# A change to a kernel

A Trainium2 kernel in raw Bass. Each change is traced through the code before it is run; then its result is given, and at the end why.

## The inputs

From the reference program:

~~~python
kernel_name = 'mk_vit_tower_cls_d2_tok_img256_r4_427aee'
~~~

The reference program's inputs, by name, type and shape:

~~~text
x: float32 [4, 3, 64, 64]
cls_tok: float32 [1, 1, 64]
L0_tok_ln1_g: float32 [192]
L0_tok_ln1_b: float32 [192]
L0_tok_W1: float32 [192, 64]
L0_tok_b1: float32 [64]
L0_tok_ln2_g: float32 [64]
L0_tok_ln2_b: float32 [64]
L0_tok_Wp1: float32 [64, 64]
L0_tok_bp1: float32 [64]
L0_tok_lnp_g: float32 [64]
L0_tok_lnp_b: float32 [64]
L0_tok_Wp2: float32 [64, 64]
L0_tok_bp2: float32 [64]
L0_attn_log_lambda_real: float32 [64]
L0_attn_lambda_imag: float32 [64]
L0_attn_log_dt: float32 [64]
L0_attn_B: float32 [64, 64]
L0_attn_C_real: float32 [64, 64]
L0_attn_C_imag: float32 [64, 64]
L0_ffn_Wq_pk: float32 [64, 512]
L0_ffn_pk_keys: float32 [2, 64, 8, 32]
L0_ffn_Wq: float32 [64, 512]
L0_ffn_keys_table: float32 [32768, 64]
L0_ffn_values_table: float32 [32768, 64]
L0_ffn_Wo: float32 [512, 64]
L1_attn_W1: float32 [64, 64]
L1_attn_W2: float32 [64, 64]
L1_attn_bias: float32 [64]
L1_attn_memory_weights: float32 [41, 64]
L1_ffn_Wr: float32 [64, 8]
L1_ffn_br: float32 [8]
L1_ffn_W1: float32 [8, 64, 64]
L1_ffn_b1: float32 [8, 64]
L1_ffn_g1: float32 [8, 64]
L1_ffn_be1: float32 [8, 64]
L1_ffn_m1: float32 [8, 64]
L1_ffn_v1: float32 [8, 64]
L1_ffn_W2: float32 [8, 64, 64]
L1_ffn_b2: float32 [8, 64]
L1_ffn_g2: float32 [8, 64]
L1_ffn_be2: float32 [8, 64]
L1_ffn_m2: float32 [8, 64]
L1_ffn_v2: float32 [8, 64]
L1_ffn_Wo: float32 [8, 64, 64]
L1_ffn_bo: float32 [8, 64]
~~~

## The kernel

This version passes the check below. Parts that the changes do not touch are left out, as marked.

~~~python
from collections import namedtuple
from contextlib import ExitStack
import concourse.bass as bass
from concourse import mybir
ALU = mybir.AluOpType
ACT = mybir.ActivationFunctionType
AX = mybir.AxisListType.X
F32 = mybir.dt.float32
BF16 = mybir.dt.bfloat16
NB = 4
D = 64
SEG = 64
REP = 3
T = 1 + REP * SEG
TOK = NB * SEG
FLAT = NB * (T - 1) + 1
CLS = FLAT - 1
TIMED = NB * T
HALF_F = [(0, 2 * (T - 1)), (2 * (T - 1), FLAT)]
HALF_T = [(0, 2 * T), (2 * T, TIMED)]
PATCH = 192
PC = PATCH // 2
EPS = 1e-5
TOP_LINKS = 13
BN_EPS = 1e-3
H = 8
NK = 64
TOPK = 16
DK = 32
GUARD = 60.0
SLACK = float(2 ** -22)
NEG = -3.0e38
STAIR = [TOPK // (a + 1) for a in range(TOPK)]
NCAND = sum(STAIR)
WIDE = FLAT + FLAT % 2
WH = WIDE // 2
TILE = 128
NTILE = (FLAT - 1) // TILE
JH = 32
CH = 16
GRP = 4
NTG = 2 * CH // GRP
ND, NE, NW = 4, 2, 4
HALF_CH = CH
Q_AT, QK_AT, VW_AT, PT_AT, Y_AT = 0, 2, 6, 10, 12
QS_AT, EXP_AT, VS_AT, PTS_AT = 2, 7, 9, 12
MASK_AT, REC_AT, RES_AT = 4, 8, 14
TAPS = 40
PAIRS = (TAPS + 2) // 2
E_ = 8
EP = E_ // 2
C64 = dict(tok_b1=0, ln2_g=1, ln2_b=2, bp1=3, lnp_g=4, lnp_b=5, bp2=6, cls=7, l1_bias=8, m0=9,
           Wp1=10, Wp2=74, BT2=138, W1=266, W2=330, Wr=394, end=402)
C128 = dict(lr=0, li=1, ldt=2, CriT=3, CirT=67, end=131)
CC = dict(ident=0, m0=TILE, m1=2 * TILE, end=2 * TILE + T)
MOE_P = 10
SEMS = """
in_x in_tokp in_p64 in_p128 in_const in_sel in_keys in_wqo in_moe in_moe_w in_fir
ones_ready pool_chain dve_chain top_chain
tok_mean tok_xc tok_sq tok_var tok_std tok_xn tok_z tok_zb tok_h tok_hb silu_e silu_out tok_o tok_ready cls_ready
ssm_exp ssm_n2 ssm_rn ssm_r2 ssm_r ssm_r0 ssm_rinv ssm_ri2 ssm_phase ssm_wc ssm_bx ssm_g ssm_q ssm_q2 ssm_y res_flat
pk_m pk_mc identb_ready sel_ready xst_ready sim_done sims_ready cut_e cut_es s0p_ready zinv_ready
s1h s1r s1m s1p_ready s0q_ready settled tr0_done tr0_read trz_done trz_read tr1_done tr1_read even_ready
b_ready d_ready e_ready w_ready w_used acc_read
tab0 tab1 tab2 tab3 tab4 tab5 tab6 tab7
timed_ready wst_ready kvh_ready q_done q_ready qk_done sc_ready nm_ready p_exp rec_ready p_ready pt_done pt_ready
vw_done vw_ready pv_done res_att
fir_w fir_pad fir_in fir_tot fir_tb fir_tbs fir_done res_fir
bn_sd bn_rec bn_ready
moe_feat moe_log moe_nm moe_le moe_gate moe_gt moe_gts moe_gb moe_gbs moe_h1 moe_a1 moe_h2 moe_a2 moe_w2g moe_y out_ready
out_done
""".split()
Semaphores = namedtuple("Semaphores", SEMS)
LN_SEMS = ("mean", "xc", "sq", "var", "std", "out")
LnSemaphores = namedtuple("LnSemaphores", LN_SEMS)
def tower(nc, xT, tokp, p64, p128, const, sel, pkw, table, wqo, fir, moe, moe_w, out):
    with ExitStack() as ctx:
        def sb(name, shape, dt=F32):
            return ctx.enter_context(nc.sbuf_tensor(name, shape, dt))
        ps = ctx.enter_context(nc.psum_tensor("ps", [128, 8, 512], F32))
        s = Semaphores(*[ctx.enter_context(nc.semaphore(n)) for n in SEMS])
        LN_BASE = dict(ln2=0, lnp=1, lns=2, lnf=3, lna=5, lnm=7)
        ln = LnSemaphores(*[ctx.enter_context(nc.semaphore("ln_" + n)) for n in LN_SEMS])
        kv = sb("kv", [128, H, WIDE])
        zbc = sb("zbc", [128, H, WIDE])
        rings = sb("rings", [128, (ND + NE + NW) * WIDE])
        taken = {}
        def part(region, shape, dt=F32, stage=0):
            flat = region.rearrange("p a b -> p (a b)") if region.ndim == 3 else region
            flat = flat if region.dtype == F32 else flat.bitcast(F32)
            n = 1
            for x in shape[1:]:
                n *= x
            words = n if dt == F32 else n // 2
            at = taken.get((region.name, stage), 0)
            taken[region.name, stage] = at + words
            assert at + words <= flat.shape[1]
            v = flat[0:shape[0], at:at + words]
            v = v if dt == F32 else v.bitcast(dt)
            names = "abcde"[:len(shape) - 1]
            if len(names) > 1:
                v = v.rearrange(f"p ({' '.join(names)}) -> p {' '.join(names)}",
                                **dict(zip(names[1:], shape[2:])))
            return v
        x_sb = part(zbc[:], [PC, 2, TOK])
        tokp_sb = sb("tokp_sb", [PC, 4 + 2 * D])
        p64_sb = sb("p64_sb", [D, C64["end"]])
        p128_sb = sb("p128_sb", [128, C128["end"]])
        const_sb = sb("const_sb", [128, CC["end"]])
        sel_sb = sb("sel_sb", [3 * JH, CH, 128], BF16)
        pkw_sb = part(zbc[:], [128, 2, 4, 64])
        fir_sb = sb("fir_sb", [128, PAIRS + 1 + 2 * D])
# ... lines 113 to 118 left out
        def col(name, n=1):
            return p64_sb[:, C64[name]:C64[name] + n]
        def par(name, n=1):
            return p128_sb[:, C128[name]:C128[name] + n]
        ident = const_sb[:, CC["ident"]:CC["ident"] + 128]
        mask0 = const_sb[:, CC["m0"]:CC["m0"] + TILE]
# ... lines 125 to 136 left out
        g_sb = part(kv[:], [128, NB, T])
        res = sb("res", [D, FLAT])
        x1 = part(zbc[:], [D, TOK + 1])
        x2 = sb("x2", [D, FLAT])
        m_sb = sb("m_sb", [D, 2 * H * NK])
        identb = sb("identb", [128, 128], BF16)
        xst = sb("xst", [D, 2, TILE])
        sim = part(rings[:], [128, 2, 2 * H, NK])
        rest_sims = part(kv[:], [128, 2 * H, NK], stage=1)
        top = part(rings[:], [128, 2 * H, TOPK])
        cand = part(kv[:], [128, 2, H, NCAND], stage=1)
        best = sb("best", [128, H, TOPK])
        cut = sb("cut", [128, 3, H])
        ez = sb("ez", [128, 2, H, TOPK])
        zinv = sb("zinv", [128, 2, H])
        s0p = part(rings[:], [128, 2, H, 2, NK])
        s1p = part(rings[:], [128, 2, 2 * H, 3, JH], BF16)
        s1r = part(rings[:], [128, 2 * H, JH])
        s0t = sb("s0t", [128, H, WIDE])
        s1t_all = sb("s1t", [128, 2 * H, WIDE], BF16)
        s1t = s1t_all[0:3 * JH]
        tab_sb = sb("tab_sb", [128, NTG, GRP, 128])
        ring = rings[:].rearrange("p (a n) -> p a n", n=WIDE)
        d_sb, e_sb, w_sb = ring[:, 0:ND], ring[:, ND:ND + NE], ring[:, ND + NE:ND + NE + NW]
        tab_in = [s.tab0, s.tab1, s.tab2, s.tab3, s.tab4, s.tab5, s.tab6, s.tab7]
        x2t = sb("x2t", [D, TIMED])
        rest = sb("rest", [D, TIMED])
        wqo_sb = sb("wqo_sb", [128, H, D])
        wst = sb("wst", [128, D])
        kvh = sb("kvh", [128, NB, T])
        q_sb = sb("q_sb", [D, NB, T])
        a0 = sb("a0", [TILE, NB, TILE])
        a1 = sb("a1", [T - TILE, NB, T])
        amax = sb("amax", [TILE, 2, NB])
        asum = sb("asum", [TILE, 2, NB])
        arec = sb("arec", [TILE, 2, NB])
        pt0 = sb("pt0", [TILE, NB, TILE])
        pt1 = sb("pt1", [TILE, NB, T - TILE])
        pt2 = sb("pt2", [T - TILE, NB, T - TILE])
        vw0 = sb("vw0", [TILE, NB, D])
        vw1 = sb("vw1", [T - TILE, NB, D])
        def settle(eng):
            eng.sem_inc(s.settled, 1)
        sel_in = part(rings[:], [3 * JH, CH, 128], stage=1)
        moew = part(s0t[:], [128, 5, E_ * D])
        xpad = part(s0t[:], [128, NB, TAPS + T])
        firw = part(s0t[:], [128, PAIRS, D])
        firm = part(s0t[:], [128, PAIRS])
        xl = part(s1t_all[:], [D, TIMED])
        h1 = part(s1t_all[:], [128, 2, NB, T])
        h2 = part(s1t_all[:], [128, 2, NB, T])
        gb = part(s1t_all[:], [128, EP, T])
        tot = sb("tot", [D, 3, NB])
        feat = sb("feat", [D, T])
        lg = sb("lg", [TILE, 3, 2, E_])
        lsum = sb("lsum", [TILE, 3, 2])
        gt = sb("gt", [E_, T])
        w1m, w2m, wom = moew[0:D, 0], moew[:, 1].rearrange("p (a k) -> p a k", a=EP), moew[:, 2].rearrange("p (a k) -> p a k", a=EP)
        bom, brm, e8m = moew[0:E_, 3, 0:D], moew[0:1, 3, D:D + E_], moew[0:E_, 4].rearrange("p (a k) -> p a k", a=EP)
        pe = act = dve = None
        nlink = [0]
        def link(ins):
            nlink[0] += 1
            ins.then_inc(s.dve_chain, 1)
            dve.wait_ge(s.dve_chain, nlink[0])
        def ln_pe(k, src, ready, need, parts, banks):
            for i, (a, b) in enumerate(parts):
                pe.wait_ge(ready, need[i])
                nc.tensor.matmul(ps[0:D, banks[0] + i, 0:b - a], ones64[:], src[:, a:b],
                                 start=True, stop=True).then_inc(ln.mean, 1)
            for i, (a, b) in enumerate(parts):
                pe.wait_ge(ln.sq, LN_BASE[k] + i + 1)
                nc.tensor.matmul(ps[0:D, banks[1] + i, 0:b - a], ones64[:], lnw[:, 1, a:b],
                                 start=True, stop=True).then_inc(ln.var, 1)
        def ln_act(k, parts, banks):
            for i, (a, b) in enumerate(parts):
                act.wait_ge(ln.xc, LN_BASE[k] + i + 1)
                nc.scalar.activation(lnw[:, 1, a:b], lnw[:, 0, a:b], ACT.Square).then_inc(ln.sq, 1)
            for i, (a, b) in enumerate(parts):
                act.wait_ge(ln.var, LN_BASE[k] + i + 1)
                nc.scalar.activation(lnw[:, 2, a:b], ps[0:D, banks[1] + i, 0:b - a], ACT.Sqrt,
                                     bias=eps_sb[0:D, 0:1]).then_inc(ln.std, 1)
        def ln_dve(k, src, dst, parts, banks, affine=None):
            for i, (a, b) in enumerate(parts):
                dve.wait_ge(ln.mean, LN_BASE[k] + i + 1)
                nc.vector.tensor_tensor(lnw[:, 0, a:b], src[:, a:b], ps[0:D, banks[0] + i, 0:b - a],
                                        ALU.subtract).then_inc(ln.xc, 1)
            for i, (a, b) in enumerate(parts):
# ... lines 225 to 227 left out
                if affine:
                    link(last)
                    last = nc.vector.tensor_scalar(dst[:, a:b], dst[:, a:b], affine[0], affine[1],
                                                   ALU.mult, ALU.add)
                last.then_inc(ln.out, 1)
        block = ctx.enter_context(nc.Block())
        @block.sync
        def _(sp):
# ... lines 236 to 244 left out
            with sp.Fori(0, H - 1) as h:
                for g in range(NTG):
                    sp.wait_ge(s.w_used, NW + h * 2 * CH + (g + 1) * GRP)
                    sp.dma_start(tab_sb[:, g], table[bass.ds((h + 1) * NTG + g, 1)]
                                 .rearrange("o p c k -> (o p) c k")).then_inc(tab_in[g], 16)
            sp.wait_ge(s.w_used, NW + H * 2 * CH)
            sp.dma_start(moew, moe_w).then_inc(s.in_moe_w, 16)
            for a, (lo, hi) in enumerate(HALF_T):
# ... lines 253 to 256 left out
        def _(pool):
            n = [0]
            def pl(ins):
                n[0] += 1
                ins.then_inc(s.pool_chain, 1)
                pool.wait_ge(s.pool_chain, n[0])
            nc.gpsimd.memset(onesp[:], 1.0 / PATCH)
            nc.gpsimd.memset(ones64[:], 1.0 / D)
# ... lines 265 to 268 left out
            def c(k):
                return sp_[:, k:k + 1]
            tt, ts, stt = nc.gpsimd.tensor_tensor, nc.gpsimd.tensor_scalar, nc.gpsimd.scalar_tensor_tensor
            pool.wait_ge(s.in_p128, 16)
            pool.wait_ge(s.ssm_exp, 2)
            pl(ts(c(DT), c(DT), 0.005, 0.1, ALU.max, ALU.min))
            pl(tt(c(AR), c(DT), c(EL), ALU.mult))
# ... lines 276 to 281 left out
            pl(tt(c(N2), c(OM), c(OM), ALU.mult))
            tt(c(N2), c(N2), c(AI2), ALU.add).then_inc(s.ssm_n2, 1)
            pl(tt(c(T1), c(AR2), c(AI2), ALU.add))
            pl(ts(c(T1), c(T1), -1.0, 1.0, ALU.mult, ALU.add))
            pl(tt(c(BRE), c(DT), c(OM), ALU.mult))
            pl(tt(c(BIM), c(DT), c(AI), ALU.mult))
            pool.wait_ge(s.ssm_rn, 1)
            pl(tt(c(ARE), c(T1), c(RN), ALU.mult))
            pl(tt(c(AIM), c(AI), c(RN), ALU.mult))
# ... lines 291 to 294 left out
            pl(tt(c(T1), c(AIM), c(AIM), ALU.mult))
            tt(c(R2), c(R2), c(T1), ALU.add).then_inc(s.ssm_r2, 1)
            pool.wait_ge(s.ssm_rinv, 1)
            pl(tt(c(T1), c(R2), c(RI), ALU.mult))
            pl(tt(c(R), c(R), c(T1), ALU.add))
            ts(c(R), c(R), 0.5, None, ALU.mult).then_inc(s.ssm_r, 1)
            pool.wait_ge(s.ssm_ri2, 1)
            pl(nc.gpsimd.memset(ph[:, 0, 0:1], 1.0))
            pl(nc.gpsimd.memset(ph[:, 1, 0:1], 0.0))
# ... lines 304 to 306 left out
            while m < T - 1:
                w = min(m, T - 1 - m)
                cm, sm = ph[:, 0, m:m + 1], ph[:, 1, m:m + 1]
                cs, ss = ph[:, 0, 1:1 + w], ph[:, 1, 1:1 + w]
                ts(pht[:, 0, 0:w], ss, sm, None, ALU.mult)
                pl(ts(pht[:, 1, 0:w], ss, cm, None, ALU.mult))
                ts(ph[:, 0, m + 1:m + 1 + w], cs, cm, None, ALU.mult)
                pl(ts(ph[:, 1, m + 1:m + 1 + w], cs, sm, None, ALU.mult))
                tt(ph[:, 0, m + 1:m + 1 + w], ph[:, 0, m + 1:m + 1 + w], pht[:, 0, 0:w], ALU.subtract)
                pl(tt(ph[:, 1, m + 1:m + 1 + w], ph[:, 1, m + 1:m + 1 + w], pht[:, 1, 0:w], ALU.add))
                m += w
            for lo, a, b, neg in ((0, BRE, BIM, False), (D, BIM, BRE, True)):
                q = slice(lo, lo + D)
                pl(ts(pin[q, :], ph[q, 0, :], sp_[q, a:a + 1], None, ALU.mult))
                pl(ts(pin2[q, :], ph[q, 1, :], sp_[q, b:b + 1], None, ALU.mult))
                last = tt(pin[q, :], pin[q, :], pin2[q, :], ALU.subtract if neg else ALU.add)
                pl(last) if lo == 0 else last.then_inc(s.ssm_phase, 1)
            pool.wait_ge(s.ssm_phase, 1)
            pl(ts(wcs[0:D, 0, :], p128_sb[0:D, C128["CriT"]:C128["CriT"] + D], 1.0, None, ALU.mult))
            pl(ts(wcs[D:128, 0, :], p128_sb[D:128, C128["CriT"]:C128["CriT"] + D], -1.0, None, ALU.mult))
            ts(wcs[:, 1, :], par("CirT", D), -1.0, None, ALU.mult).then_inc(s.ssm_wc, 1)
            pool.wait_ge(s.ssm_g, NB)
            nc.gpsimd.memset(vq[:, 1, CLS:CLS + 1], 0.0)
            tt(vq[:, 1, 0:CLS].rearrange("p (b t) -> p b t", b=NB), g_sb[:, :, 1:T],
               ph[:, 1, 1:T].unsqueeze(1).broadcast_to([128, NB, T - 1]), ALU.mult).then_inc(s.ssm_q2, 1)
            nc.gpsimd.memset(s0t[:, :, FLAT:WIDE], -1.0)
            nc.gpsimd.memset(s1t[:, :, FLAT:WIDE], 0.0).then_inc(s.even_ready, 1)
            def pieces(u, n, rows):
                pool.wait_ge(s.s1h, n + 1)
                pool.wait_ge(s.s1p_ready, n + 1)
                tt(s1r[0:rows], sim[0:rows, u, H:2 * H].rearrange("p h (j k) -> p (h j) k", j=2),
                   s1p[0:rows, u, :, 0], ALU.subtract).then_inc(s.s1r, 1)
                pool.wait_ge(s.s1m, n + 1)
                tt(s1p[0:rows, u, :, 2], s1r[0:rows], s1p[0:rows, u, :, 1], ALU.subtract).then_inc(s.s1p_ready, 1)
                pool.wait_ge(s.s0p_ready, n + 1)
                tt(s0p[0:rows, u, :, 1], sim[0:rows, u, 0:H], cut[0:rows, 2].unsqueeze(2).broadcast_to([rows, H, NK]),
                   ALU.subtract).then_inc(s.s0q_ready, 1)
            pool.sem_inc(s.s1p_ready, 1)
            with pool.Fori(0, NTILE // 2) as i:
                for u in range(2):
                    pieces(u, 2 * i + u, TILE)
            pieces(0, NTILE, 1)
            with pool.Fori(0, H) as h:
                pool.wait_ge(s.acc_read, h + 2)
                pool.wait_ge(s.vw_done, 2 * h + 1)
                kh, zh = kv[:, bass.ds(h, 1), :], zbc[:, bass.ds(h, 1), :]
                tt(kvh[:, :, 1:T], kh[:, :, 0:CLS].rearrange("p o (b t) -> p (o b) t", b=NB),
                   zh[:, :, 0:CLS].rearrange("p o (b t) -> p (o b) t", b=NB), ALU.mult)
                tt(kvh[:, :, 0:1], kh[:, :, CLS:FLAT].broadcast_to([128, NB, 1]),
                   zh[:, :, CLS:FLAT].broadcast_to([128, NB, 1]), ALU.mult).then_inc(s.kvh_ready, 1)
                for a in range(2):
                    b2 = slice(2 * a, 2 * a + 2)
                    pool.wait_ge(s.rec_ready, 2 * h + a + 1)
                    tt(a0[:, b2], a0[:, b2], arec[:, 0, b2].unsqueeze(2).broadcast_to([TILE, 2, TILE]), ALU.mult)
                    tt(a1[:, b2], a1[:, b2], arec[0:T - TILE, 1, b2].unsqueeze(2).broadcast_to([T - TILE, 2, T]),
                       ALU.mult).then_inc(s.p_ready, 1)
            pool.wait_ge(s.bn_rec, 1)
            prm = moe_sb[:].rearrange("p a (l k) -> p a l k", l=2)
            pl(tt(bn[:, 0], prm[:, :, :, 1], bn[:, 0], ALU.mult))
            pl(tt(bn[:, 2], prm[:, :, :, 0], prm[:, :, :, 3], ALU.subtract))
            pl(tt(bn[:, 2], bn[:, 2], bn[:, 0], ALU.mult))
            tt(bn[:, 1], bn[:, 2], prm[:, :, :, 2], ALU.add).then_inc(s.bn_ready, 1)
            pool.wait_ge(s.in_fir, 16)
            pool.wait_ge(s.w_used, NW + H * 2 * CH)
            nc.gpsimd.memset(xpad[:, :, 0:TAPS + 1], 0.0)
            pl(ts(firm, fir_sb[:, 0:PAIRS], fir_sb[:, PAIRS:PAIRS + 1], None, ALU.subtract))
            pl(tt(firw, firm.unsqueeze(2).broadcast_to([128, PAIRS, D]),
                  fir_sb[:, PAIRS + 1:PAIRS + 1 + D].unsqueeze(1).broadcast_to([128, PAIRS, D]), ALU.mult))
            pl(nc.gpsimd.memset(firw[D:128, PAIRS - 1], 0.0))
            nc.gpsimd.tensor_copy(firw[0:D, 0], fir_sb[0:D, PAIRS + 1 + D:PAIRS + 1 + 2 * D]).then_inc(s.fir_w, 1)
        @block.scalar
        def _(act_):
            nonlocal act
            act = act_
            act.wait_ge(s.ones_ready, 1)
            act.wait_ge(s.tok_xc, 1)
            nc.scalar.activation(tk[:, 1], tk[:, 0], ACT.Square).then_inc(s.tok_sq, 1)
            act.wait_ge(s.in_p128, 16)
            nc.scalar.activation(sp_[:, 0:1], par("lr"), ACT.Exp).then_inc(s.ssm_exp, 1)
            nc.scalar.activation(sp_[:, 1:2], par("ldt"), ACT.Exp).then_inc(s.ssm_exp, 1)
# ... lines 387 to 390 left out
            nc.scalar.activation(tz[:, 0], ps[0:D, 2, 0:TOK], ACT.Identity, bias=col("tok_b1")).then_inc(s.tok_zb, 1)
            nc.scalar.copy(u_sb[:, TOK:TOK + 1], col("cls")).then_inc(s.cls_ready, 1)
            act.wait_ge(s.ssm_r2, 1)
            nc.scalar.activation(sp_[:, 13:14], sp_[:, 12:13], ACT.Sqrt).then_inc(s.ssm_r0, 1)
# ... lines 395 to 403 left out
            act.wait_ge(s.in_sel, 16)
            nc.scalar.copy(sel_sb[:], sel_in).then_inc(s.sel_ready, 1)
            act.wait_ge(s.in_moe, 16)
            nc.scalar.activation(bn[:, 3], moe_sb[:].rearrange("p a (l k) -> p a l k", l=2)[:, :, :, 4], ACT.Sqrt,
                                 bias=eps_sb[:, 1:2]).then_inc(s.bn_sd, 1)
            act.wait_ge(s.in_const, 16)
            nc.scalar.copy(identb[:], ident).then_inc(s.identb_ready, 1)
            mv = m_sb[:].rearrange("p (g q k) -> p g q k", g=4, q=4)
            for q in range(4):
                act.wait_ge(s.pk_m, q + 1)
                nc.scalar.copy(mv[:, :, q], ps[0:D, 4 * (q % 2) + q // 2, 0:4 * NK].rearrange("p (g k) -> p g k", g=4)
                               ).then_inc(s.pk_mc, 1)
            ln_act("lnf", HALF_F, (3, 5))
            def stage_tile(u, lo, rows):
                nc.scalar.copy(xst[:, u, 0:rows], x2[:, lo]).then_inc(s.xst_ready, 1)
            def scores_out(u, n, rows):
                act.wait_ge(s.sim_done, n + 1)
                for k in range(2):
                    nc.scalar.copy(sim[0:rows, u, 8 * k:8 * k + 8], ps[0:rows, k, :].rearrange("p (h k) -> p h k", k=NK)
                                   ).then_inc(s.sims_ready, 1)
                act.wait_ge(s.sims_ready, 2 * n + 2)
                nc.scalar.copy(s1p[0:rows, u, :, 0], sim[0:rows, u, H:2 * H].rearrange("p h (j k) -> p (h j) k", j=2)
                               ).then_inc(s.s1h, 1)
                act.wait_ge(s.s1r, n + 1)
                nc.scalar.copy(s1p[0:rows, u, :, 1], s1r[0:rows]).then_inc(s.s1m, 1)
            def turned_out(n, lo, rows):
                act.wait_ge(s.cut_e, n + 1)
                nc.scalar.activation(ez[0:rows, 1], ez[0:rows, 0], ACT.Exp).then_inc(s.cut_es, 1)
                act.wait_ge(s.tr0_done, n + 1)
                nc.scalar.copy(s0t[:, :, lo], ps[:, 2:4, :].rearrange("p a (h k) -> p (a h) k", h=4)[:, :, 0:rows]
                               ).then_inc(s.tr0_read, 1)
                act.wait_ge(s.tr1_done, n + 1)
                nc.scalar.copy(s1t[:, :, lo], ps[0:3 * JH, 6:8, :].bitcast(BF16).rearrange("p a (h k) -> p (a h) k", h=8)[:, :, 0:rows]
                               ).then_inc(s.tr1_read, 1)
                act.wait_ge(s.trz_done, n + 1)
                nc.scalar.copy(zbc[:, :, lo], ps[:, 4:6, :].rearrange("p a (h k) -> p (a h) k", h=4)[:, :, 0:rows]
                               ).then_inc(s.trz_read, 1)
# ... lines 441 to 443 left out
            with act.Fori(0, NTILE // 2 - 1) as i:
                for u in range(2):
                    n = 2 * i + u
                    stage_tile(1 - u, bass.ds((n + 1) * TILE, TILE), TILE)
                    scores_out(1 - u, n + 1, TILE)
                    turned_out(n, bass.ds(n * TILE, TILE), TILE)
            n = NTILE - 2
            stage_tile(1, slice(n * TILE + TILE, CLS), TILE)
            scores_out(1, n + 1, TILE)
            turned_out(n, slice(n * TILE, n * TILE + TILE), TILE)
            stage_tile(0, slice(CLS, FLAT), 1)
            scores_out(0, NTILE, 1)
            turned_out(n + 1, slice(n * TILE + TILE, CLS), TILE)
            turned_out(NTILE, slice(CLS, FLAT), 1)
            def head_weights(h):
                act.wait_ge(s.vw_done, 2 * h + 1)
                nc.scalar.copy(wst[:].unsqueeze(1), wqo_sb[:, bass.ds(h, 1), :]).then_inc(s.wst_ready, 1)
            def queries_out(h, a):
                act.wait_ge(s.q_done, 2 * h + a + 1)
                nc.scalar.mul(q_sb[:, 2 * a:2 * a + 2].rearrange("p b t -> p (b t)"), ps[0:D, 6, 0:2 * T],
                              float(D) ** -0.5).then_inc(s.q_ready, 1)
            def values_out(h, a):
                act.wait_ge(s.vw_done, 2 * h + a + 2)
                nc.scalar.copy(vw0[:, 2 * a:2 * a + 2], ps[:, 6, 0:2 * D].rearrange("p (b e) -> p b e", b=2))
                nc.scalar.copy(vw1[:, 2 * a:2 * a + 2],
                               ps[0:T - TILE, 6, 2 * D:4 * D].rearrange("p (b e) -> p b e", b=2)
                               ).then_inc(s.vw_ready, 1)
            def prob_exps(h, a):
                act.wait_ge(s.nm_ready, 2 * h + a + 1)
                for b in range(2 * a, 2 * a + 2):
                    nc.scalar.activation(a0[:, b], a0[:, b], ACT.Exp, bias=amax[:, 0, b:b + 1],
                                         accum_out=asum[:, 0, b:b + 1])
                    last = nc.scalar.activation(a1[:, b], a1[:, b], ACT.Exp, bias=amax[0:T - TILE, 1, b:b + 1],
                                                accum_out=asum[0:T - TILE, 1, b:b + 1])
                last.then_inc(s.p_exp, 1)
            def probs_out(h, a):
                n1, b2 = T - TILE, slice(2 * a, 2 * a + 2)
                act.wait_ge(s.pt_done, 2 * h + a + 1)
                nc.scalar.copy(pt0[:, b2], ps[:, 6, 0:2 * TILE].rearrange("p (b i) -> p b i", b=2))
                nc.scalar.copy(pt1[:, b2], ps[:, 6, 2 * TILE:2 * T].rearrange("p (b i) -> p b i", b=2))
                nc.scalar.copy(pt2[:, b2], ps[0:n1, 7, 0:2 * n1].rearrange("p (b i) -> p b i", b=2)
                               ).then_inc(s.pt_ready, 1)
            def attend(h, c):
                a, k = c // HALF_CH, c % HALF_CH
                if c == 0:
                    head_weights(h)
                for at, step in ((QS_AT, queries_out), (EXP_AT, prob_exps), (VS_AT, values_out), (PTS_AT, probs_out)):
                    if k == at:
                        step(h, a)
            def sums_out(h):
                act.wait_ge(s.w_used, NW + (h + 1) * 2 * CH)
                nc.scalar.copy(kv[:, bass.ds(h, 1), :].rearrange("p o (a n) -> p (o a) n", a=2),
                               ps[:, 4:6, 0:WH]).then_inc(s.acc_read, 1)
            def exps(h, before):
                for c in range(2 * CH):
                    act.wait_ge(s.d_ready, h * 2 * CH + c + 1)
                    nc.scalar.activation(e_sb[:, c % NE], d_sb[:, c % ND], ACT.Exp).then_inc(s.e_ready, 1)
                    if before is not None:
                        if c == 1:
                            sums_out(before)
                        attend(before, c)
            act.wait_ge(s.in_wqo, 16)
            exps(0, None)
            with act.Fori(0, H - 1) as i:
                exps(i + 1, i)
            sums_out(H - 1)
            for c in range(2 * CH):
                attend(H - 1, c)
            ln_act("lna", HALF_T, (2, 4))
            act.wait_ge(s.fir_w, 1)
            for a in range(2):
                act.wait_ge(ln.out, LN_BASE["lna"] + a + 1)
                nc.scalar.copy(xpad[0:D, 2 * a:2 * a + 2, TAPS:TAPS + T],
                               xl[:, 2 * a * T:(2 * a + 2) * T].rearrange("p (b t) -> p b t", b=2)).then_inc(s.fir_in, 1)
            act.wait_ge(s.fir_tb, 1)
            nc.scalar.activation(tot[:, 2], ps[0:D, 6, 0:NB], ACT.Identity, bias=col("l1_bias")).then_inc(s.fir_tbs, 1)
            ln_act("lnm", HALF_T, (2, 4))
            act.wait_ge(s.moe_nm, 1)
            for f, rows in ((0, TILE), (1, T - TILE)):
                last = nc.scalar.activation(lg[0:rows, 1, f], lg[0:rows, 0, f], ACT.Exp, bias=lsum[0:rows, 0, f:f + 1],
                                            accum_out=lsum[0:rows, 1, f:f + 1])
            last.then_inc(s.moe_le, 1)
            act.wait_ge(s.bn_ready, 1)
            for p in range(EP):
# ... lines 528 to 534 left out
                if p == 0:
                    act.wait_ge(s.moe_gt, 1)
                    nc.scalar.copy(gt[:], ps[0:E_, 7, 0:T]).then_inc(s.moe_gts, 1)
                    act.wait_ge(s.moe_gb, 1)
                    nc.scalar.copy(gb.rearrange("p (c a) t -> p c (a t)", c=2), ps[:, 6:8, 0:2 * T]).then_inc(s.moe_gbs, 1)
        @block.vector
        def _(dve_):
# ... lines 542 to 544 left out
            dve.wait_ge(s.tok_mean, 1)
            nc.vector.tensor_tensor(tk[:, 0], x_sb[:], ps[0:PC, 0, 0:TOK].unsqueeze(1).broadcast_to([PC, 2, TOK]),
                                    ALU.subtract).then_inc(s.tok_xc, 1)
            dve.wait_ge(s.tok_std, 1)
# ... lines 549 to 552 left out
            for c in range(2):
                nc.vector.tensor_scalar(tk[:, 3, c], tk[:, 3, c], tokp_sb[:, c:c + 1], tokp_sb[:, 2 + c:3 + c],
                                        ALU.mult, ALU.add).then_inc(s.tok_xn, 1)
            dve.wait_ge(s.ssm_n2, 1)
            nc.vector.reciprocal(sp_[:, 8:9], sp_[:, 7:8]).then_inc(s.ssm_rn, 1)
# ... lines 558 to 586 left out
            for b in range(NB):
                nc.vector.tensor_tensor_scan(g_sb[:, b], sp_[:, 13:14].broadcast_to([128, T]), v[:, b], 0.0,
                                             ALU.mult, ALU.add).then_inc(s.ssm_g, 1)
            dve.wait_ge(s.ssm_g, NB)
            nc.vector.tensor_copy(vq[:, 0, CLS:CLS + 1], g_sb[:, 0, 0:1])
# ... lines 592 to 609 left out
            def shaped(ap):
                return ap.rearrange("p (b t) -> p b t", b=NB)
# ... lines 612 to 616 left out
            def best_tile(u, n, rows):
                k = [0]
                sm, tp = sim[0:rows, u], top[0:rows]
                def lk(ins):
                    k[0] += 1
                    ins.then_inc(s.top_chain, 1)
                    dve.wait_ge(s.top_chain, n * TOP_LINKS + k[0])
                    settle(dve)
# ... lines 625 to 670 left out
                nc.vector.tensor_tensor(s0p[0:rows, u, :, 0], sm[:, 0:H],
                                        cut[0:rows, 2].unsqueeze(2).broadcast_to([rows, H, NK]),
                                        ALU.subtract).then_inc(s.s0p_ready, 1)
                dve.wait_ge(s.cut_es, n + 1)
                lk(nc.vector.reduce_sum(cut[0:rows, 0], ez[0:rows, 1], AX))
                nc.vector.reciprocal(zinv[0:rows, u], cut[0:rows, 0]).then_inc(s.zinv_ready, 1)
                assert k[0] == TOP_LINKS
            with dve.Fori(0, NTILE // 2) as i:
                for u in range(2):
                    best_tile(u, 2 * i + u, TILE)
            best_tile(0, NTILE, 1)
            dve.sem_inc(s.w_used, NW)
            dve.wait_ge(s.even_ready, 1)
            dve.wait_ge(s.tr0_read, NTILE + 2)
            def add(h, c):
                dve.wait_ge(s.b_ready, h * 2 * CH + c + 1)
                nc.vector.tensor_tensor(d_sb[:, c % ND].rearrange("p (a n) -> p a n", a=2),
                                        ps[:, 2 * (c % 2):2 * (c % 2) + 2, 0:WH],
                                        s0t[:, bass.ds(h, 1), :].rearrange("p o (a n) -> p (o a) n", a=2),
                                        ALU.add).then_inc(s.d_ready, 1)
            def weigh(h, c):
                dve.wait_ge(s.e_ready, h * 2 * CH + c + 1)
                dve.wait_ge(s.w_used, h * 2 * CH + c + 1)
                nc.vector.scalar_tensor_tensor(w_sb[:, c % NW], d_sb[:, c % ND], 0.0, e_sb[:, c % NE],
                                               ALU.is_ge, ALU.mult).then_inc(s.w_ready, 1)
            def mask_scores(h, a):
                n1, b2 = T - TILE, slice(2 * a, 2 * a + 2)
                dve.wait_ge(s.qk_done, 2 * h + a + 1)
                nc.vector.tensor_tensor(a0[:, b2], ps[:, 6, 0:2 * TILE].rearrange("p (b j) -> p b j", b=2),
                                        mask0.unsqueeze(1).broadcast_to([TILE, 2, TILE]), ALU.add)
                nc.vector.tensor_tensor(a1[:, b2], ps[0:n1, 7, 0:2 * T].rearrange("p (b j) -> p b j", b=2),
                                        mask1.unsqueeze(1).broadcast_to([n1, 2, T]), ALU.add).then_inc(s.sc_ready, 1)
                dve.wait_ge(s.sc_ready, 2 * h + a + 1)
                nc.vector.tensor_reduce(amax[:, 0, b2], a0[:, b2], AX, ALU.max, negate=True)
                nc.vector.tensor_reduce(amax[0:n1, 1, b2], a1[:, b2], AX, ALU.max, negate=True).then_inc(s.nm_ready, 1)
            def invert_sums(h, a):
                n1, b2 = T - TILE, slice(2 * a, 2 * a + 2)
                dve.wait_ge(s.p_exp, 2 * h + a + 1)
                nc.vector.reciprocal(arec[:, 0, b2], asum[:, 0, b2])
                nc.vector.reciprocal(arec[0:n1, 1, b2], asum[0:n1, 1, b2]).then_inc(s.rec_ready, 1)
            def to_residual(h, a):
                lo, hi = HALF_T[a]
                dve.wait_ge(s.pv_done, 2 * h + a + 1)
                nc.vector.tensor_tensor(rest[:, lo:hi], rest[:, lo:hi], ps[0:D, 7, 0:2 * T], ALU.add).then_inc(s.res_att, 1)
            def attend(h, c):
                for at, step in ((MASK_AT, mask_scores), (REC_AT, invert_sums), (RES_AT, to_residual)):
                    if c % HALF_CH == at:
                        step(h, c // HALF_CH)
            def head(h, before, last):
                for c in range(2 * CH):
                    if c < 2 * CH - 1:
                        add(h, c + 1)
                    elif not last:
                        add(h + 1, 0)
                    weigh(h, c)
                    if before is not None:
                        attend(before, c)
            add(0, 0)
            head(0, None, False)
            with dve.Fori(0, H - 2) as i:
                head(i + 1, i, False)
            head(H - 1, H - 2, True)
            for c in range(2 * CH):
                attend(H - 1, c)
            ln_dve("lna", rest, xl, HALF_T, (2, 4))
            dve.wait_ge(s.fir_w, 1)
            for a in range(2):
                dve.wait_ge(ln.out, LN_BASE["lna"] + a + 1)
                nc.vector.tensor_copy(xpad[D:128, 2 * a:2 * a + 2, TAPS + 1:TAPS + T],
                                      xl[:, 2 * a * T:(2 * a + 2) * T].rearrange("p (b t) -> p b t", b=2)[:, :, 0:T - 1]
                                      ).then_inc(s.fir_pad, 1)
            link(nc.vector.reduce_sum(tot[:, 0], shaped(xl), AX))
            nc.vector.tensor_scalar(tot[:, 1], tot[:, 0], col("m0"), None, ALU.mult).then_inc(s.fir_tot, 1)
            dve.wait_ge(s.fir_tbs, 1)
            for b in range(NB):
                if b % 2 == 0:
                    dve.wait_ge(s.fir_done, b // 2 + 1)
                r = rest[:, b * T:(b + 1) * T]
                nc.vector.scalar_tensor_tensor(r, ps[0:D, b // 2, (b % 2) * T:(b % 2 + 1) * T], tot[:, 2, b:b + 1], r,
                                               ALU.add, ALU.add).then_inc(s.res_fir, 1)
            ln_dve("lnm", rest, xl, HALF_T, (2, 4))
            dve.wait_ge(ln.out, LN_BASE["lnm"] + 2)
            nc.vector.reduce_sum(feat[:], shaped(xl).rearrange("p b t -> p t b"), AX).then_inc(s.moe_feat, 1)
            dve.wait_ge(s.moe_log, 1)
            for f, rows in ((0, TILE), (1, T - TILE)):
                link(nc.vector.tensor_scalar(lg[0:rows, 0, f], ps[0:rows, 6, f * E_:(f + 1) * E_], 1.0 / NB, None, ALU.mult))
                last = nc.vector.tensor_reduce(lsum[0:rows, 0, f:f + 1], lg[0:rows, 0, f], AX, ALU.max, negate=True)
            last.then_inc(s.moe_nm, 1)
            dve.wait_ge(s.moe_le, 1)
            for f, rows in ((0, TILE), (1, T - TILE)):
                link(nc.vector.reciprocal(lsum[0:rows, 2, f:f + 1], lsum[0:rows, 1, f:f + 1]))
                nc.vector.tensor_scalar(lg[0:rows, 2, f], lg[0:rows, 1, f], lsum[0:rows, 2, f:f + 1], None,
                                        ALU.mult).then_inc(s.moe_gate, 1)
            dve.wait_ge(s.moe_gbs, 1)
            for p in range(EP):
                dve.wait_ge(s.moe_a2, p + 1)
                nc.vector.tensor_tensor(h2[:, p % 2], h2[:, p % 2], gb[:, p].unsqueeze(1).broadcast_to([128, NB, T]),
                                        ALU.mult).then_inc(s.moe_w2g, 1)
            dve.wait_ge(s.moe_y, EP)
            for a, (lo, hi) in enumerate(HALF_T):
                nc.vector.tensor_tensor(rest[:, lo:hi], rest[:, lo:hi], ps[0:D, 4 + a, 0:2 * T], ALU.add
                                        ).then_inc(s.out_ready, 1)
        @block.tensor
        def _(pe_):
# ... lines 775 to 818 left out
            def scores(u, n, rows):
                pe.wait_ge(s.xst_ready, n + 1)
                pe.wait_ge(s.sims_ready, 2 * n)
                for k in range(2):
                    last = mm(ps[0:rows, k, :], xst[:, u, 0:rows], m_sb[:, 512 * k:512 * k + 512], start=True, stop=True)
                last.then_inc(s.sim_done, 1)
            def turn(u, n, rows):
# ... lines 826 to 840 left out
                pe.wait_ge(s.trz_read, n + 1)
                for h in range(H):
                    last = mm(ps[:, 4 + h // 4, (h % 4) * 128:(h % 4) * 128 + rows],
                              zinv[0:rows, u, h:h + 1].broadcast_to([rows, 128]), ident[0:rows, 0:rows],
                              start=True, stop=True)
                last.then_inc(s.trz_done, 1)
            pe.wait_ge(s.identb_ready, 1)
            for read in (s.tr0_read, s.tr1_read, s.trz_read):
                pe.sem_inc(read, 1)
            scores(0, 0, TILE)
            with pe.Fori(0, NTILE // 2 - 1) as i:
                for u in range(2):
                    scores(1 - u, 2 * i + u + 1, TILE)
                    turn(u, 2 * i + u, TILE)
            scores(1, NTILE - 1, TILE)
            turn(0, NTILE - 2, TILE)
            scores(0, NTILE, 1)
            turn(1, NTILE - 1, TILE)
            turn(0, NTILE, 1)
            pe.wait_ge(s.sel_ready, 1)
            pe.wait_ge(s.even_ready, 1)
            pe.wait_ge(s.trz_read, NTILE + 2)
            def spread(h, c, free):
                if free:
                    pe.wait_ge(s.d_ready, h * 2 * CH + c - 1)
                for a in range(2):
                    last = mm(ps[:, 2 * (c % 2) + a, 0:WH], sel_sb[:, c % CH],
                              s1t[:, bass.ds(2 * h + c // CH, 1), a * WH:(a + 1) * WH], start=True, stop=True)
                last.then_inc(s.b_ready, 1)
            def gather(h, c):
                if c == 0:
                    pe.wait_ge(s.acc_read, h + 1)
                if c % GRP == 0:
                    pe.wait_ge(tab_in[c // GRP], 16 * (h + 1))
                pe.wait_ge(s.w_ready, h * 2 * CH + c + 1)
                for a in range(2):
                    last = mm(ps[:, 4 + a, 0:WH], tab_sb[:, c // GRP, c % GRP], w_sb[:, c % NW, a * WH:(a + 1) * WH],
                              start=(c == 0), stop=(c == 2 * CH - 1))
                last.then_inc(s.w_used, 1)
            n1 = T - TILE
            def queries(h, a):
                if a == 0:
                    pe.wait_ge(s.wst_ready, h + 1)
                    settle(pe)
                lo, hi = HALF_T[a]
                mm(ps[0:D, 6, 0:2 * T], wst[0:D], x2t[:, lo:hi], start=True, stop=True).then_inc(s.q_done, 1)
            def key_scores(h, a):
                pe.wait_ge(s.q_ready, 2 * h + a + 1)
                pe.wait_ge(s.res_att, 2 * h + a + 1)
                if a == 0:
                    pe.wait_ge(s.kvh_ready, h + 1)
                for b in range(2):
                    mm(ps[:, 6, b * TILE:(b + 1) * TILE], q_sb[:, 2 * a + b, 0:TILE], kvh[0:D, 2 * a + b, 0:TILE],
                       start=True, stop=True)
                for b in range(2):
                    last = mm(ps[0:n1, 7, b * T:(b + 1) * T], q_sb[:, 2 * a + b, TILE:T], kvh[0:D, 2 * a + b],
                              start=True, stop=True)
                last.then_inc(s.qk_done, 1)
            def values(h, a):
                pe.wait_ge(s.sc_ready, 2 * h + a + 1)
                for b in range(2):
                    mm(ps[:, 6, b * D:(b + 1) * D], kvh[D:128, 2 * a + b, 0:TILE], wst[D:128], start=True, stop=True)
                for b in range(2):
                    at = 2 * D + b * D
                    last = mm(ps[0:n1, 6, at:at + D], kvh[D:128, 2 * a + b, TILE:T], wst[D:128], start=True, stop=True)
                last.then_inc(s.vw_done, 1)
            def turn_probs(h, a):
                pe.wait_ge(s.vw_ready, 2 * h + a + 1)
                pe.wait_ge(s.p_ready, 2 * h + a + 1)
                for b in range(2):
                    at = 2 * TILE + b * n1
                    nc.tensor.transpose(ps[:, 6, b * TILE:(b + 1) * TILE], a0[:, 2 * a + b], ident)
                    nc.tensor.transpose(ps[:, 6, at:at + n1], a1[:, 2 * a + b, 0:TILE], ident[0:n1, 0:n1])
                    last = nc.tensor.transpose(ps[0:n1, 7, b * n1:(b + 1) * n1], a1[:, 2 * a + b, TILE:T], ident[0:n1, 0:n1])
                last.then_inc(s.pt_done, 1)
            def output(h, a):
                pe.wait_ge(s.pt_ready, 2 * h + a + 1)
                settle(pe)
                for b in range(2):
                    y = ps[0:D, 7, b * T:(b + 1) * T]
                    mm(y[:, 0:TILE], vw0[:, 2 * a + b], pt0[:, 2 * a + b], start=True, stop=True)
                    mm(y[:, TILE:T], vw0[:, 2 * a + b], pt1[:, 2 * a + b], start=True, stop=False)
                    last = mm(y[:, TILE:T], vw1[:, 2 * a + b], pt2[:, 2 * a + b], start=False, stop=True)
                last.then_inc(s.pv_done, 1)
            def attend(h, c):
                for at, step in ((Q_AT, queries), (QK_AT, key_scores), (VW_AT, values), (PT_AT, turn_probs), (Y_AT, output)):
                    if c % HALF_CH == at:
                        step(h, c // HALF_CH)
            def pe_head(h, before, last):
                for c in range(2 * CH):
                    if c < 2 * CH - 3:
                        spread(h, c + 3, True)
                    elif not last:
                        spread(h + 1, c - (2 * CH - 3), True)
                    gather(h, c)
                    if before is not None:
                        attend(before, c)
# ... lines 938 to 965 left out
            def layer1(p):
                if p:
                    pe.wait_ge(s.moe_a1, p)
                for a, (lo, hi) in enumerate(HALF_T):
                    last = mm(ps[:, a, 0:2 * T], w1m[:, p * 128:(p + 1) * 128], xl[:, lo:hi], start=True, stop=True)
                last.then_inc(s.moe_h1, 1)
# ... lines 972 to 1003 left out
def layouts(inp):
# ... lines 1005 to 1012 left out
    BT = f["L0_attn_B"].T
# ... lines 1014 to 1060 left out
def kernel(**inputs):
# ... lines 1062 to 1067 left out
    for name, a in layouts(inputs).items():
        arrays[f"in_{name}"] = a
        args[name] = nc.dram_tensor(f"in_{name}", a.shape, _mybir.dt.from_np(a.dtype), kind="ExternalInput").ap()
    out = nc.dram_tensor("out", (D, TIMED), F32, kind="ExternalOutput").ap()
# ... lines 1072 to 1075 left out
~~~

## The check

Each version is built for the chip and then run in the instruction-level simulator with its race detector on. The run must end, and the outputs must be finite and agree with the reference within bounds. A version can fail by a data race, a semaphore race, a deadlock, NaN or inf, wrong values, a read of memory that it has not written, or a refusal by the build. The simulator fills memory that was never written with NaN and refuses most reads of bytes that still belong to an earlier tile.

## Change 1, to the kernel above

~~~diff
--- before.py
+++ after.py
@@ -41,6 +41,9 @@
 GRP = 4
 NTG = 2 * CH // GRP
 ND, NE, NW = 4, 2, 4
+POOL_EVERY = 4
+PCH = 2 * CH // POOL_EVERY
+VCH = 2 * CH - PCH
 HALF_CH = CH
 Q_AT, QK_AT, VW_AT, PT_AT, Y_AT = 0, 2, 6, 10, 12
 QS_AT, EXP_AT, VS_AT, PTS_AT = 2, 7, 9, 12
@@ -61,7 +64,7 @@
 ssm_exp ssm_n2 ssm_rn ssm_r2 ssm_r ssm_r0 ssm_rinv ssm_ri2 ssm_phase ssm_wc ssm_bx ssm_g ssm_q ssm_q2 ssm_y res_flat
 pk_m pk_mc identb_ready sel_ready xst_ready sim_done sims_ready cut_e cut_es s0p_ready zinv_ready
 s1h s1r s1m s1p_ready s0q_ready settled tr0_done tr0_read trz_done trz_read tr1_done tr1_read even_ready
-b_ready d_ready e_ready w_ready w_used acc_read
+b_ready bs_ready dp_ready d_ready e_ready w_ready w_used acc_read
 tab0 tab1 tab2 tab3 tab4 tab5 tab6 tab7
 timed_ready wst_ready kvh_ready q_done q_ready qk_done sc_ready nm_ready p_exp rec_ready p_ready pt_done pt_ready
 vw_done vw_ready pv_done res_att
@@ -158,6 +161,7 @@
         tab_sb = sb("tab_sb", [128, NTG, GRP, 128])
         ring = rings[:].rearrange("p (a n) -> p a n", n=WIDE)
         d_sb, e_sb, w_sb = ring[:, 0:ND], ring[:, ND:ND + NE], ring[:, ND + NE:ND + NE + NW]
+        bs_sb = sb("bs_sb", [128, 2, WH])
         tab_in = [s.tab0, s.tab1, s.tab2, s.tab3, s.tab4, s.tab5, s.tab6, s.tab7]
         x2t = sb("x2t", [D, TIMED])
         rest = sb("rest", [D, TIMED])
@@ -177,6 +181,10 @@
         vw1 = sb("vw1", [T - TILE, NB, D])
         def settle(eng):
             eng.sem_inc(s.settled, 1)
+        def pool_adds(c):
+            return c % POOL_EVERY == POOL_EVERY - 1
+        def nth(h, c):
+            return h * PCH + c // POOL_EVERY + 1 if pool_adds(c) else h * VCH + c - c // POOL_EVERY + 1
         sel_in = part(rings[:], [3 * JH, CH, 128], stage=1)
         moew = part(s0t[:], [128, 5, E_ * D])
         xpad = part(s0t[:], [128, NB, TAPS + T])
@@ -346,7 +354,12 @@
                 for u in range(2):
                     pieces(u, 2 * i + u, TILE)
             pieces(0, NTILE, 1)
-            with pool.Fori(0, H) as h:
+            def pool_add(h, c):
+                pool.wait_ge(s.bs_ready, nth(h, c))
+                pool.wait_ge(s.w_used, h * 2 * CH + c + 1)
+                settle(pool)
+                tt(d_sb[:, c % ND], bs_sb[:].rearrange("p a n -> p (a n)").unsqueeze(1), s0t[:, bass.ds(h, 1), :], ALU.add).then_inc(s.dp_ready, 1)
+            def normed_kv(h):
                 pool.wait_ge(s.acc_read, h + 2)
                 pool.wait_ge(s.vw_done, 2 * h + 1)
                 kh, zh = kv[:, bass.ds(h, 1), :], zbc[:, bass.ds(h, 1), :]
@@ -354,12 +367,28 @@
                    zh[:, :, 0:CLS].rearrange("p o (b t) -> p (o b) t", b=NB), ALU.mult)
                 tt(kvh[:, :, 0:1], kh[:, :, CLS:FLAT].broadcast_to([128, NB, 1]),
                    zh[:, :, CLS:FLAT].broadcast_to([128, NB, 1]), ALU.mult).then_inc(s.kvh_ready, 1)
-                for a in range(2):
-                    b2 = slice(2 * a, 2 * a + 2)
-                    pool.wait_ge(s.rec_ready, 2 * h + a + 1)
-                    tt(a0[:, b2], a0[:, b2], arec[:, 0, b2].unsqueeze(2).broadcast_to([TILE, 2, TILE]), ALU.mult)
-                    tt(a1[:, b2], a1[:, b2], arec[0:T - TILE, 1, b2].unsqueeze(2).broadcast_to([T - TILE, 2, T]),
-                       ALU.mult).then_inc(s.p_ready, 1)
+            def normed_probs(h, a):
+                b2 = slice(2 * a, 2 * a + 2)
+                pool.wait_ge(s.rec_ready, 2 * h + a + 1)
+                tt(a0[:, b2], a0[:, b2], arec[:, 0, b2].unsqueeze(2).broadcast_to([TILE, 2, TILE]), ALU.mult)
+                tt(a1[:, b2], a1[:, b2], arec[0:T - TILE, 1, b2].unsqueeze(2).broadcast_to([T - TILE, 2, T]),
+                   ALU.mult).then_inc(s.p_ready, 1)
+            def attend(h, c):
+                if c == 1:
+                    normed_kv(h)
+                if c % HALF_CH == REC_AT:
+                    normed_probs(h, c // HALF_CH)
+            def pool_head(h, before):
+                for c in range(2 * CH):
+                    if pool_adds(c):
+                        pool_add(h, c)
+                    if before is not None:
+                        attend(before, c)
+            pool_head(0, None)
+            with pool.Fori(0, H - 1) as i:
+                pool_head(i + 1, i)
+            for c in range(2 * CH):
+                attend(H - 1, c)
             pool.wait_ge(s.bn_rec, 1)
             prm = moe_sb[:].rearrange("p a (l k) -> p a l k", l=2)
             pl(tt(bn[:, 0], prm[:, :, :, 1], bn[:, 0], ALU.mult))
@@ -496,8 +525,11 @@
                                ps[:, 4:6, 0:WH]).then_inc(s.acc_read, 1)
             def exps(h, before):
                 for c in range(2 * CH):
-                    act.wait_ge(s.d_ready, h * 2 * CH + c + 1)
+                    act.wait_ge(s.dp_ready if pool_adds(c) else s.d_ready, nth(h, c))
                     nc.scalar.activation(e_sb[:, c % NE], d_sb[:, c % ND], ACT.Exp).then_inc(s.e_ready, 1)
+                    if pool_adds(c + 2):
+                        act.wait_ge(s.b_ready, h * 2 * CH + c + 3)
+                        nc.scalar.copy(bs_sb[:], ps[:, 2 * (c % 2):2 * (c % 2) + 2, 0:WH]).then_inc(s.bs_ready, 1)
                     if before is not None:
                         if c == 1:
                             sums_out(before)
@@ -719,7 +751,8 @@
             def head(h, before, last):
                 for c in range(2 * CH):
                     if c < 2 * CH - 1:
-                        add(h, c + 1)
+                        if not pool_adds(c + 1):
+                            add(h, c + 1)
                     elif not last:
                         add(h + 1, 0)
                     weigh(h, c)
@@ -862,7 +895,7 @@
             pe.wait_ge(s.trz_read, NTILE + 2)
             def spread(h, c, free):
                 if free:
-                    pe.wait_ge(s.d_ready, h * 2 * CH + c - 1)
+                    pe.wait_ge(s.bs_ready if pool_adds(c - 2) else s.d_ready, nth(h, c - 2))
                 for a in range(2):
                     last = mm(ps[:, 2 * (c % 2) + a, 0:WH], sel_sb[:, c % CH],
                               s1t[:, bass.ds(2 * h + c // CH, 1), a * WH:(a + 1) * WH], start=True, stop=True)
~~~

### Trace

1. The hunks, in order.
- Constants: `POOL_EVERY = 4`, `PCH = 8`, `VCH = 24`.
- Semaphores `bs_ready` and `dp_ready`.
- Buffer `bs_sb` [128, 2, 385] fp32, 3080 bytes per partition.
- Helpers `pool_adds` (c = 3, 7, ..., 31) and `nth`.
- Pool: the plain per-head loop becomes `pool_head`, with `pool_add`, `normed_kv` and `normed_probs`. It writes `d_sb` slot 3.
- ScalarE `exps`: it waits on `dp_ready` or `d_ready`, and copies PSUM banks 2, 3 into `bs_sb`.
- VectorE `head`: it skips `add` for pool chunks.
- PE `spread`: its free wait is split between `bs_ready` and `d_ready`.

2. Counting. For a vector chunk, `nth` gives h*24 + c - c//4 + 1: c = 0, 1, 2, 4 give 1, 2, 3, 4, and c = 30 gives 24. For a pool chunk, c = 3 gives 1 and c = 31 gives 8. The head totals 24 and 8 match the increments.

3. Does `nth` hold for negative chunks? `spread(h + 1, 0, True)` passes c-2 = -2. -2 % 4 = 2, so this is `d_ready`, with (h+1)*24 - 2 + 1 + 1 = (h+1)*24: chunk 30 of head h. `spread(h + 1, 1, True)` passes -1, a pool chunk: (h+1)*8 - 1 + 1 = (h+1)*8, chunk 31's copy. Chunk 2 passes 0 and waits for (h+1)*24 + 1. All three name the previous user of the banks.

4. PSUM banks. The copy at c = 1 reads `ps[:, 2 * (c % 2):...]`, banks 2 and 3, where spread 3 writes. It waits for `b_ready` h*32 + 4, which is spread 3. Spread 3 waited for add 1, the last vector read of those banks. Spread 5 waits for `bs_ready` 1, and add 5 waits for spread 5. ScalarE and VectorE therefore never meet in banks 2 and 3. The PSUM page's same-bank collision rule is met; meanwhile spread 4 uses banks 0 and 1.

5. `bs_sb` has one slot. Can the copy for chunk 7 overwrite it while Pool reads chunk 3? The copy comes after exp(5) on ScalarE, and exp(3) had to pass `act.wait_ge(s.dp_ready ...)` at 1, which `pool_add(0,3)` raises on completion. Across heads, exp(h-1,31) waits for dp 8h before the copy in head h. This is ordered.

6. `d_sb` slot 3. `pool_add(h,c)` waits for `w_used` h*32+c+1. With the seed of 4, that means gathers through chunk c-4 are complete. Gather c-4 waited for `w_ready`, whose weigh waited for `e_ready`, so both readers have finished. In head 1, c = 3 needs 36, so 32 gathers are done. The new weigh reads Pool's data through dp_ready, then exp, then e_ready.

7. The first Pool write into `rings`, formerly `sim`, `s0p` and `s1p`. Pool waits for `bs_ready` 1. The copy behind it waited for spread 3, which PE issues after its turns and after `trz_read`. ScalarE had also waited for `d_ready` 2, behind VectorE's `best_tile` calls and `tr0_read`. The `s0t` bytes come from ScalarE's copies and Pool's memset; `even_ready` and `tr0_read` are waited for on that chain, so Pool is not relying on queue order. `turn` and `best_tile` are partly left out.

8. Semaphore identity. `bs_ready` is raised by ScalarE only, `dp_ready` by Pool only and `d_ready` by VectorE only. `w_used` gets its seed before PE can gather, since each gather needs a later weigh. `settled` gains Pool increments, but no printed line waits on it.

9. Deadlock, start of a head. ScalarE at c = 1 needs spread 3 before `sums_out(before)`. PE issues spread(h,3) ahead of gather(h,0), so `acc_read` does not block it; it needs add(h,1), which VectorE issues before weigh(h,0). Pool's `normed_kv(before)` then gets `acc_read`, and PE's `key_scores` at c = 2 gets `kvh_ready`. Pool adds chunk 3 next.

10. Deadlock, middle. Pool at c = 8 waits for `rec_ready` from VectorE's trip 8. That needs weigh(8) and ScalarE's trip 7, and only pool chunks 3 and 7, both already added. ScalarE at c = 9 copies 11, needing spread 11 from PE trip 8. PE trip 10 needs copy 11 for spread 13, then `p_ready`; copy 11 precedes `values_out`. ScalarE at 12 needs `pt_done` of trip 10. At 13 it needs spread 15, which PE trip 12 issues before `output`.

11. Deadlock, second half and end. Copy 27 at c = 25 needs spread 27 from PE trip 24, before `turn_probs` at 26. Copy 31 at c = 29 needs spread 31, issued before `output` at 28. `turn_probs` at 26 needs Pool's step at 24, which depends on VectorE trip 24 and not on pool chunk 27. After head 7, Pool runs c = 1, 8, 24 of `attend(H - 1, c)` in the order the other engines use. No cycle appears.

12. Reuse at the tail. The DMA of `moew` over `s0t` waits for all 256 gathers. The last gather follows weigh 31, exp 31 and `dp_ready`, so Pool's last read is covered. Lines 938 to 965 and PE's opening spreads are left out.

13. Operands of the Pool add. All are in SBUF, as required for GPSIMD. `bs_sb` flattened and unsqueezed is [128, 1, 770], `s0t[:, bass.ds(h, 1), :]` is [128, 1, 770], and the output `d_sb[:, c % ND]` is [128, 770]. Counts and partitions agree; the output lacks the unit dimension. Would the builder refuse that? The ISA sees steps and counts, where a size-1 dimension carries nothing. The Trainium skill does not say whether the builder compares ranks, so this remains an open risk. The ScalarE copy is [128, 2, 385] on both sides.

14. Space. Printed `sb` tensors come to about 196,000 bytes before the addition, and several (`lnw`, `ph`, `moe_sb`) are in left-out lines, possibly inside shared regions. The total cannot be formed; growth is 3080 bytes.

15. Values. The copy and the add are fp32 with the same two operands, so the threshold and exponential see the same sums.

16. Forecast: a pass. The riskiest new access is the reuse of single-slot `bs_sb`, closed by exp's `dp_ready` wait at `nth(h, c)`. The remaining doubt is a build refusal over the output's rank or over space.

Verdict before the run: it passes the check (chance of passing: 77 in 100).

### Result

The version failed with a data race.

~~~text
RaceCondition: Single-core race (core 0)
WRITE(rings) without proper synchronization with prior op READ(rings) which is DVE instruction #673, but this WRITE is only synchronized with DVE instructions through #672.
Prior Instruction I-1667 : DVE TensorScalarPtr wait:S[w_used]>=2 out=[dt.float32@rings_set+5390:[[7700, 128], [1, 770]]] in=[dt.float32@rings_set+770:[[7700, 128], [1, 770]], 0, dt.float32@rings_set+3850:[[7700, 128], [1, 770]]] op0=AluOpType.is_ge reverse0=False op1=AluOpType.mult reverse1=False apply_transpose=False is_tensor_scalar_addr=False is_scalar_tensor_tensor=True is_tensor_tensor_scan=False negate_second_output=False  update:S[w_ready]++1
Current Instruction I-747 : ACT Activation wait:S[dp_ready]>=1 out=[dt.float32@rings_set+3850:[[7700, 128], [1, 770]]] in=[dt.float32@rings_set+2310:[[7700, 128], [1, 770]], 0, 1, 0] func=ActivationFunctionType.Exp  update:S[e_ready]++1
~~~

## Trying a fix

The message says ScalarE's exp of chunk 3 writes `rings` word 3850, slot 1 of `e_sb`, after only `dp_ready` 1. DVE #673, the prior `weigh(0, 1)`, reads that slot; the write is ordered only through DVE #672. With `NE` = 2, exp(c) needs weigh(c-2) finished. VectorE used to issue weigh(c-2) before add(c), so `d_ready` of add(c) covered it. The hunks that skip `add` for pool chunks and switch the exp's wait to `dp_ready` removed that cover; Pool's own `w_used` wait reaches only chunk c-4. The repair must order exp(c) after weigh(c-2), whose `w_ready` count is h*32 + c - 1. ScalarE is the place, since it writes the slot. Vector chunks keep their cover; all eight pool chunks share this line.

~~~diff
--- before.py
+++ after.py
@@ -526,4 +526,6 @@
             def exps(h, before):
                 for c in range(2 * CH):
+                    if pool_adds(c):
+                        act.wait_ge(s.w_ready, h * 2 * CH + c - 1)
                     act.wait_ge(s.dp_ready if pool_adds(c) else s.d_ready, nth(h, c))
                     nc.scalar.activation(e_sb[:, c % NE], d_sb[:, c % ND], ACT.Exp).then_inc(s.e_ready, 1)
~~~

For chunk 3 the new wait is `w_ready` 2, raised by `weigh(0, 1)`; for chunk 31 it is h*32 + 30, by weigh 29. `w_ready` has one raiser in the printed lines and no seed. weigh(c-2) needs only exp(c-2) and older gathers, as the old add(c) did, so no new cycle arises. No memory is added. The remaining doubt is a second fault, such as a left-out line that still expects the old `d_ready` total. Chance of passing: 88 in 100.

The patched version passed the check.

The run confirms that the race is gone and no later fault shows in the simulator; the patched version was not run on a chip. The patch cures the fault: the added order is the one that reuse of the slot needs, and Pool keeps its adds. No other printed place needs it. The forecast's "needs only exp(c-2) and older gathers" is false: in VectorE's order weigh(c-2) also follows add(c-1) and its `b_ready` wait. The old add(c) stood behind these too, so no cycle follows.

## Why change 1 failed

The rule comes from the code and the message: overwriting a slot that another engine reads needs a wait that implies its last reader finished. Before the change, `d_ready` implied it through VectorE's order. ScalarE's wait for add c-1 proves only weigh c-3.

On a chip `weigh` could read values that the next exp has already overwritten (inferred, not run): the engines run independently. By the Trainium skill's SBUF page, a Pool instruction reading SBUF can block a VectorE one with two SBUF inputs, so `weigh` could be held until `dp_ready` fires.

The trace in hindsight. No step visited the `e_sb` ring. Steps 5 and 6 asked who last used `bs_sb` and `d_sb` slot 3, but the changed line `act.wait_ge(s.dp_ready if pool_adds(c) else s.d_ready, nth(h, c))` guards a write to `e_sb[:, c % NE]` as well as the read of `d_sb`. Step 5 used that wait to protect `bs_sb` and never asked what the old `d_ready` had also ordered. The printed `NE` and the order of calls in `head` were enough to ask it.

Step 15's claim that the exponential and threshold see the same sums did not cover the weights that `weigh` then reads. Step 16's pass was therefore unsupported, and its claim that the reuse of `bs_sb` was the riskiest new access was false: that reuse was ordered, while the reuse of the `e_sb` slot was not. Step 13's doubt over rank and step 14's over space did not materialise: the version built and ran.

To carry over. When a producer moves to another engine and a consumer's wait moves with it, list every buffer the old wait protected, including the output slot that the consumer overwrites, and check that the new semaphore chain reaches that slot's last reader. Count seeded increments as proving nothing about the work that they stand in for, here the gathers.
